# Phase 1 input loads on the sync queue: start-up order of the first loads, context prefetched one batch ahead, and the matching loop split in `steps`

A Trainium2 kernel in raw Bass, reviewed for correctness before it was run.

## The reference

~~~python
import numpy as np
import jax
import jax.numpy as jnp
def _softmax(x, axis=-1):
    return jax.nn.softmax(x, axis=axis)
def _gelu(x):
    return jax.nn.gelu(x, approximate=True)
def _silu(x):
    return jax.nn.silu(x)
def _sigmoid(x):
    return jax.nn.sigmoid(x)
def _layernorm(x, axis=-1, eps=1e-05):
    m = jnp.mean(x, axis=axis, keepdims=True)
    v = jnp.var(x, axis=axis, keepdims=True)
    return (x - m) / jnp.sqrt(v + eps)
def _scatter_add(tgt, idx, src, axis=0):
    return tgt.at[idx].add(src)
def _segment_sum(src, seg, n):
    return jax.ops.segment_sum(src, seg, n)
kernel_name = 'mk_flamingo_gated_d1_seqx_r2_793fd1'
def setup_inputs(seed: int=0):
    np.random.seed(seed)
    _w = jnp.asarray
    def _rec_inputs():
        import jax
        import jax.numpy as jnp
        _rk = jax.random.key(seed)
        x = 4.136e-05 + 0.9999 * jax.random.normal(jax.random.fold_in(_rk, 1), (4, 1024, 1024), jnp.float32)
        _lenS = 1024 - jax.random.randint(jax.random.fold_in(_rk, 7), (4,), 0, max(1, 1024 // 4) + 1, jnp.int32)
        _lenS2 = 1024 - jax.random.randint(jax.random.fold_in(_rk, 8), (4,), 0, max(1, 1024 // 4) + 1, jnp.int32)
        _ctx_1024P = jax.random.normal(jax.random.fold_in(_rk, 11), (4, 16, 512), jnp.float32)
        _ctx_1024c = jax.random.dirichlet(jax.random.fold_in(_rk, 511), 0.3 * jnp.ones((16,), jnp.float32), (4, 1024))
        _ctx_1024t = jnp.einsum('bsk,bkd->bsd', _ctx_1024c, _ctx_1024P)
        _ctx_1024t = _ctx_1024t * jax.lax.rsqrt(jnp.mean(jnp.square(_ctx_1024t)) + 1e-12) * 0.953939
        ctx_1024 = -0.000292821 + 1.00034 * (_ctx_1024t + 0.3 * jax.random.normal(jax.random.fold_in(_rk, 611), (4, 1024, 512), jnp.float32))
        _g = jax.random.normal(jax.random.fold_in(_rk, 9001), (2, 1), jnp.float32)
        _g = jnp.sign(_g) * jnp.maximum(jnp.abs(_g), 1.0) + (_g == 0) * 1.0
        g_xattn = _g[0]
        g_ffn = _g[1]
        return (x, ctx_1024, g_xattn, g_ffn)
    x, ctx_1024, g_xattn, g_ffn = _rec_inputs()
    def _L0_xattn_setup():
        import jax, jax.numpy as jnp
        import numpy as np
        import math
        B, L, DM = (2, 1024, 512)
        DS, DC, EXP = (16, 4, 2)
        DI = EXP * DM
        DR = math.ceil(DM / 16)
        DT_MIN, DT_MAX, DT_FLOOR = (0.001, 0.1, 0.0001)
        def _ssm_forward(hidden_states, z, in_proj_w, conv_w, conv_b, x_proj_w, dt_proj_w, dt_proj_b, A_log, D):
            b = hidden_states.shape[0]
            x = jnp.einsum('ed,bld->bel', in_proj_w, hidden_states)
            xp = jnp.pad(x, ((0, 0), (0, 0), (DC - 1, 0)))
            xc = jax.lax.conv_general_dilated(xp, conv_w[:, None, :], window_strides=(1,), padding='VALID', dimension_numbers=('NCH', 'OIH', 'NCH'), feature_group_count=DI)
            u = jax.nn.silu(xc + conv_b[None, :, None])
            x_dbl = jnp.einsum('ke,bel->bkl', x_proj_w, u)
            dt_lo = x_dbl[:, :DR]
            Bm = x_dbl[:, DR:DR + DS]
            Cm = x_dbl[:, DR + DS:]
            delta = jax.nn.softplus(jnp.einsum('er,brl->bel', dt_proj_w, dt_lo) + dt_proj_b[None, :, None])
            A = -jnp.exp(A_log)
            def step(state, xs):
                d_t, B_t, C_t, u_t = xs
                dA = jnp.exp(d_t[..., None] * A)
                state = state * dA + (d_t * u_t)[..., None] * B_t[:, None, :]
                y_t = jnp.einsum('ben,bn->be', state, C_t)
                return (state, y_t)
            xs = (jnp.moveaxis(delta, -1, 0), jnp.moveaxis(Bm, -1, 0), jnp.moveaxis(Cm, -1, 0), jnp.moveaxis(u, -1, 0))
            state0 = jnp.zeros((b, DI, DS), delta.dtype)
            _, ys = jax.lax.scan(step, state0, xs)
            y = jnp.moveaxis(ys, 0, -1)
            y = y + D[None, :, None] * u
            y = y * jax.nn.silu(z)
            return jnp.swapaxes(y, 1, 2)
        key = jax.random.key(seed)
        ks = jax.random.split(key, 8)
        hidden_states = jax.random.normal(ks[0], (B, L, DM), jnp.float32)
        z = jax.random.normal(ks[1], (B, DI, L), jnp.float32)
        in_proj_w = jax.random.normal(ks[2], (DI, DM), jnp.float32) * DM ** (-0.5)
        conv_w = jax.random.normal(ks[3], (DI, DC), jnp.float32) * DC ** (-0.5)
        conv_b = jnp.zeros((DI,), jnp.float32)
        x_proj_w = jax.random.normal(ks[4], (DR + 2 * DS, DI), jnp.float32) * DI ** (-0.5)
        dt_std = DR ** (-0.5)
        dt_proj_w = jax.random.uniform(ks[5], (DI, DR), jnp.float32, -dt_std, dt_std)
        dt = jnp.exp(jax.random.uniform(ks[6], (DI,), jnp.float32) * (math.log(DT_MAX) - math.log(DT_MIN)) + math.log(DT_MIN))
        dt = jnp.clip(dt, DT_FLOOR)
        dt_proj_b = dt + jnp.log(-jnp.expm1(-dt))
        A_log = jnp.log(jnp.broadcast_to(jnp.arange(1, DS + 1, dtype=jnp.float32), (DI, DS)))
        D = jnp.ones((DI,), jnp.float32)
        return dict(hidden_states=hidden_states, z=z, in_proj_w=in_proj_w, conv_w=conv_w, conv_b=conv_b, x_proj_w=x_proj_w, dt_proj_w=dt_proj_w, dt_proj_b=dt_proj_b, A_log=A_log, D=D)
    _L0_xattn_all = _L0_xattn_setup()
    _L0_xattn_in = {k: v for k, v in _L0_xattn_all.items() if k in ('in_proj_w', 'conv_w', 'conv_b', 'x_proj_w', 'dt_proj_w', 'dt_proj_b', 'A_log', 'D')}
    del _L0_xattn_all
    def _L0_ffn_setup():
        import jax, jax.numpy as jnp
        import numpy as np
        E = 32
        K = 4
        G = 4
        TG = 2
        H = 1024
        F = 512
        FS = 1024
        SCALE = 2.0
        B, S = (2, 512)
        N = B * S
        CAP = 2 * (N * K // E)
        def _gate(x, gate_w, gate_bias):
            logits = x @ gate_w.T
            scores = jax.nn.sigmoid(logits)
            sc = scores + gate_bias
            n = x.shape[0]
            grp = sc.reshape(n, G, E // G)
            group_scores = jax.lax.top_k(grp, 2)[0].sum(-1)
            _, gidx = jax.lax.top_k(group_scores, TG)
            gmask = jnp.zeros((n, G), sc.dtype).at[jnp.arange(n)[:, None], gidx].set(1.0)
            smask = jnp.repeat(gmask, E // G, axis=1)
            tmp = jnp.where(smask > 0, sc, 0.0)
            _, topk_idx = jax.lax.top_k(tmp, K)
            topk_w = jnp.take_along_axis(scores, topk_idx, axis=1)
            topk_w = topk_w / (topk_w.sum(-1, keepdims=True) + 1e-20)
            return (topk_idx, topk_w * SCALE)
        def _moe(x, topk_idx, topk_w, w1, w2, w3):
            n = x.shape[0]
            flat_e = topk_idx.reshape(-1)
            oh = jax.nn.one_hot(flat_e, E, dtype=jnp.int32)
            pos = (jnp.cumsum(oh, axis=0) * oh).sum(-1) - 1
            keep = pos < CAP
            slot = jnp.where(keep, pos, CAP)
            x_rep = jnp.repeat(x, K, axis=0)
            buf = jnp.zeros((E, CAP, H), x.dtype).at[flat_e, slot].set(x_rep, mode='drop')
            h = jax.nn.silu(jnp.einsum('ech,ehf->ecf', buf, w1)) * jnp.einsum('ech,ehf->ecf', buf, w3)
            ob = jnp.einsum('ecf,efh->ech', h, w2)
            y = ob[flat_e, jnp.minimum(slot, CAP - 1)]
            y = jnp.where(keep[:, None], y, 0.0)
            return (y.reshape(n, K, H) * topk_w[:, :, None]).sum(1)
        key = jax.random.key(seed)
        ks = jax.random.split(key, 9)
        w = 0.02
        return {'hidden_states': jax.random.normal(ks[0], (B, S, H), jnp.float32), 'gate_w': jax.random.normal(ks[1], (E, H), jnp.float32) * w, 'gate_bias': jax.random.normal(ks[2], (E,), jnp.float32) * w, 'w1': jax.random.normal(ks[3], (E, H, F), jnp.float32) * w, 'w2': jax.random.normal(ks[4], (E, F, H), jnp.float32) * w, 'w3': jax.random.normal(ks[5], (E, H, F), jnp.float32) * w, 'shared_gate': jax.random.normal(ks[6], (H, FS), jnp.float32) * w, 'shared_up': jax.random.normal(ks[7], (H, FS), jnp.float32) * w, 'shared_down': jax.random.normal(ks[8], (FS, H), jnp.float32) * w}
    _L0_ffn_all = _L0_ffn_setup()
    _L0_ffn_in = {k: v for k, v in _L0_ffn_all.items() if k in ('gate_w', 'gate_bias', 'w1', 'w2', 'w3', 'shared_gate', 'shared_up', 'shared_down')}
    del _L0_ffn_all
    return {'x': x, 'ctx_1024': ctx_1024, 'g_xattn': g_xattn, 'g_ffn': g_ffn, 'L0_xattn_in_proj_w': _L0_xattn_in['in_proj_w'], 'L0_xattn_conv_w': _L0_xattn_in['conv_w'], 'L0_xattn_conv_b': _L0_xattn_in['conv_b'], 'L0_xattn_x_proj_w': _L0_xattn_in['x_proj_w'], 'L0_xattn_dt_proj_w': _L0_xattn_in['dt_proj_w'], 'L0_xattn_dt_proj_b': _L0_xattn_in['dt_proj_b'], 'L0_xattn_A_log': _L0_xattn_in['A_log'], 'L0_xattn_D': _L0_xattn_in['D'], 'L0_ffn_gate_w': _L0_ffn_in['gate_w'], 'L0_ffn_gate_bias': _L0_ffn_in['gate_bias'], 'L0_ffn_w1': _L0_ffn_in['w1'], 'L0_ffn_w2': _L0_ffn_in['w2'], 'L0_ffn_w3': _L0_ffn_in['w3'], 'L0_ffn_shared_gate': _L0_ffn_in['shared_gate'], 'L0_ffn_shared_up': _L0_ffn_in['shared_up'], 'L0_ffn_shared_down': _L0_ffn_in['shared_down']}
def reference(x, ctx_1024, g_xattn, g_ffn, L0_xattn_in_proj_w, L0_xattn_conv_w, L0_xattn_conv_b, L0_xattn_x_proj_w, L0_xattn_dt_proj_w, L0_xattn_dt_proj_b, L0_xattn_A_log, L0_xattn_D, L0_ffn_gate_w, L0_ffn_gate_bias, L0_ffn_w1, L0_ffn_w2, L0_ffn_w3, L0_ffn_shared_gate, L0_ffn_shared_up, L0_ffn_shared_down):
    import jax
    import jax.numpy as jnp
    def _L0_xattn_ref(hidden_states, z, in_proj_w, conv_w, conv_b, x_proj_w, dt_proj_w, dt_proj_b, A_log, D):
        import jax, jax.numpy as jnp
        import numpy as np
        import math
        B, L, DM = (2, 1024, 512)
        DS, DC, EXP = (16, 4, 2)
        DI = EXP * DM
        DR = math.ceil(DM / 16)
        DT_MIN, DT_MAX, DT_FLOOR = (0.001, 0.1, 0.0001)
        def _ssm_forward(hidden_states, z, in_proj_w, conv_w, conv_b, x_proj_w, dt_proj_w, dt_proj_b, A_log, D):
            b = hidden_states.shape[0]
            x = jnp.einsum('ed,bld->bel', in_proj_w, hidden_states)
            xp = jnp.pad(x, ((0, 0), (0, 0), (DC - 1, 0)))
            xc = jax.lax.conv_general_dilated(xp, conv_w[:, None, :], window_strides=(1,), padding='VALID', dimension_numbers=('NCH', 'OIH', 'NCH'), feature_group_count=DI)
            u = jax.nn.silu(xc + conv_b[None, :, None])
            x_dbl = jnp.einsum('ke,bel->bkl', x_proj_w, u)
            dt_lo = x_dbl[:, :DR]
            Bm = x_dbl[:, DR:DR + DS]
            Cm = x_dbl[:, DR + DS:]
            delta = jax.nn.softplus(jnp.einsum('er,brl->bel', dt_proj_w, dt_lo) + dt_proj_b[None, :, None])
            A = -jnp.exp(A_log)
            def step(state, xs):
                d_t, B_t, C_t, u_t = xs
                dA = jnp.exp(d_t[..., None] * A)
                state = state * dA + (d_t * u_t)[..., None] * B_t[:, None, :]
                y_t = jnp.einsum('ben,bn->be', state, C_t)
                return (state, y_t)
            xs = (jnp.moveaxis(delta, -1, 0), jnp.moveaxis(Bm, -1, 0), jnp.moveaxis(Cm, -1, 0), jnp.moveaxis(u, -1, 0))
            state0 = jnp.zeros((b, DI, DS), delta.dtype)
            _, ys = jax.lax.scan(step, state0, xs)
            y = jnp.moveaxis(ys, 0, -1)
            y = y + D[None, :, None] * u
            y = y * jax.nn.silu(z)
            return jnp.swapaxes(y, 1, 2)
        return _ssm_forward(hidden_states, z, in_proj_w, conv_w, conv_b, x_proj_w, dt_proj_w, dt_proj_b, A_log, D)
    def _L0_ffn_ref(hidden_states, gate_w, gate_bias, w1, w2, w3, shared_gate, shared_up, shared_down):
        import jax, jax.numpy as jnp
        import numpy as np
        E = 32
        K = 4
        G = 4
        TG = 2
        H = 1024
        F = 512
        FS = 1024
        SCALE = 2.0
        B, S = (2, 512)
        N = B * S
        CAP = 2 * (N * K // E)
        def _gate(x, gate_w, gate_bias):
            logits = x @ gate_w.T
            scores = jax.nn.sigmoid(logits)
            sc = scores + gate_bias
            n = x.shape[0]
            grp = sc.reshape(n, G, E // G)
            group_scores = jax.lax.top_k(grp, 2)[0].sum(-1)
            _, gidx = jax.lax.top_k(group_scores, TG)
            gmask = jnp.zeros((n, G), sc.dtype).at[jnp.arange(n)[:, None], gidx].set(1.0)
            smask = jnp.repeat(gmask, E // G, axis=1)
            tmp = jnp.where(smask > 0, sc, 0.0)
            _, topk_idx = jax.lax.top_k(tmp, K)
            topk_w = jnp.take_along_axis(scores, topk_idx, axis=1)
            topk_w = topk_w / (topk_w.sum(-1, keepdims=True) + 1e-20)
            return (topk_idx, topk_w * SCALE)
        def _moe(x, topk_idx, topk_w, w1, w2, w3):
            n = x.shape[0]
            flat_e = topk_idx.reshape(-1)
            oh = jax.nn.one_hot(flat_e, E, dtype=jnp.int32)
            pos = (jnp.cumsum(oh, axis=0) * oh).sum(-1) - 1
            keep = pos < CAP
            slot = jnp.where(keep, pos, CAP)
            x_rep = jnp.repeat(x, K, axis=0)
            buf = jnp.zeros((E, CAP, H), x.dtype).at[flat_e, slot].set(x_rep, mode='drop')
            h = jax.nn.silu(jnp.einsum('ech,ehf->ecf', buf, w1)) * jnp.einsum('ech,ehf->ecf', buf, w3)
            ob = jnp.einsum('ecf,efh->ech', h, w2)
            y = ob[flat_e, jnp.minimum(slot, CAP - 1)]
            y = jnp.where(keep[:, None], y, 0.0)
            return (y.reshape(n, K, H) * topk_w[:, :, None]).sum(1)
        b, s, h = hidden_states.shape
        x = hidden_states.reshape(-1, h)
        topk_idx, topk_w = _gate(x, gate_w, gate_bias)
        out = _moe(x, topk_idx, topk_w, w1, w2, w3)
        shared = jax.nn.silu(x @ shared_gate) * (x @ shared_up) @ shared_down
        return (out + shared).reshape(b, s, h)
    x = x + jnp.tanh(g_xattn[0]) * _L0_xattn_ref(ctx_1024, _layernorm(x, axis=-1), L0_xattn_in_proj_w, L0_xattn_conv_w, L0_xattn_conv_b, L0_xattn_x_proj_w, L0_xattn_dt_proj_w, L0_xattn_dt_proj_b, L0_xattn_A_log, L0_xattn_D)
    x = x + jnp.tanh(g_ffn[0]) * _L0_ffn_ref(_layernorm(x, axis=-1), L0_ffn_gate_w, L0_ffn_gate_bias, L0_ffn_w1, L0_ffn_w2, L0_ffn_w3, L0_ffn_shared_gate, L0_ffn_shared_up, L0_ffn_shared_down)
    return x
_drawn_inputs = setup_inputs
def setup_inputs(seed=0):
    import zlib
    import numpy as np
    out = dict(_drawn_inputs(seed))
    spreads = {'L0_xattn_conv_b': (0.0, 0.1), 'L0_xattn_D': (1.0, 0.2)}
    factors = {'L0_xattn_dt_proj_w': 4.68}
    for name, (base, spread) in spreads.items():
        noise = np.random.default_rng([zlib.crc32(name.encode()), seed]).standard_normal(out[name].shape)
        drawn = base * np.exp(spread * noise) if base else spread * noise
        out[name] = jnp.asarray(drawn.astype(out[name].dtype))
    for name, factor in factors.items():
        out[name] = (out[name] * factor).astype(out[name].dtype)
    return out
~~~

## The kernel before

This version passed the check below.

Parts that the change does not touch are left out, as marked.

~~~python
from contextlib import ExitStack
import concourse.bass as bass
from concourse import mybir
P = 128
B, L, DM = 4, 1024, 512
DI, NST, DR, DC = 1024, 16, 32, 4
H, F, FS = 1024, 512, 1024
NE, TOPK, NG, TG = 32, 4, 4, 2
CAP = 2 * (2 * 512 * TOPK // NE)
NT = B * L
SCALE, EPS = 2.0, 1e-5
ET = DI // P
KD = DM // P
KH = H // P
TT = NT // P
ST = NE * CAP // P
TPE = CAP // P
HB = 512
NEWTON = 3
ROOT = 3 + 3 * NEWTON
CHOICE = 21
ROUTE = CHOICE + 5
DROPPED = 1 << 16
ALU = mybir.AluOpType
ACT = mybir.ActivationFunctionType
F32 = mybir.dt.float32
F32R = mybir.dt.float32r
I32 = mybir.dt.int32
U32 = mybir.dt.uint32
AX = mybir.AxisListType.X
def after(eng, sem, value):
    if isinstance(value, int):
        if value > 0:
            eng.wait_ge(sem, value)
    else:
        assert value.min_val > 0
        eng.wait_ge(sem, value)
def turns(eng, n, body, last=False, first=1):
    for i in range(first):
        body(i)
    with eng.Fori(first, n - last) as i:
        body(i)
    if last:
        body(n - 1)
class Semaphores(list):
    def __init__(self, nc, ctx):
        self.nc = nc
        ctx.callback(self.give_back)
    def give_back(self):
        self.nc.clear_and_free_semaphores(self)
        self.nc.all_engine_barrier()
    def __call__(self, name):
        self.append(self.nc.alloc_semaphore(name))
        return self[-1]
class Steps:
    def __init__(self, eng, sem, per):
        self.eng, self.sem, self.per, self.n, self.turn = eng, sem, per, 0, 0
    def start(self, turn):
        self.turn, self.n = turn, 0
    def resume(self, turn, n):
        self.turn, self.n = turn, n
    def end(self):
        assert self.n == self.per, (self.n, self.per)
    def then(self, ins, gate=None):
        ins.then_inc(self.sem, 1)
        self.n += 1
        self.eng.wait_ge(self.sem, self.turn * self.per + self.n)
        if gate is not None:
            self.eng.sem_inc(gate, 1)
def inverse_root(st, dve, y, var, tmp):
    st.then(dve.tensor_scalar(tmp[:, 0:1], var, EPS, None, ALU.add))
    st.then(dve.tensor_scalar(tmp[:, 1:2].bitcast(I32), tmp[:, 0:1].bitcast(I32), 1, None, ALU.arith_shift_right))
    st.then(dve.tensor_scalar(y.bitcast(I32), tmp[:, 1:2].bitcast(I32), -1.0, float(0x5F3759DF), ALU.mult, ALU.add))
    for _ in range(NEWTON):
        st.then(dve.scalar_tensor_tensor(out=tmp[:, 1:2], in0=y, scalar=y, in1=tmp[:, 0:1], op0=ALU.mult, op1=ALU.mult))
        st.then(dve.tensor_scalar(tmp[:, 1:2], tmp[:, 1:2], -0.5, 1.5, ALU.mult, ALU.add))
        st.then(dve.tensor_tensor(y, y, tmp[:, 1:2], ALU.mult))
def mamba_inputs(nc, io, dr):
    with ExitStack() as ctx:
        sb = lambda name, shape, dt=F32: ctx.enter_context(nc.sbuf_tensor(name, shape, dt))
        sem = Semaphores(nc, ctx)
        DT, LOG, SR = ET + 2, ET + 4, 4
        w_in = sb("w_in", [P, KD, DI])
        w_x = sb("w_x", [P, ET, DR + 2 * NST])
        w_dt = sb("w_dt", [DR, DI])
        conv_w = sb("conv_w", [P, ET, DC])
        conv_b = sb("conv_b", [P, ET])
        dt_b = sb("dt_b", [P, ET])
        a_neg = sb("a_neg", [P, ET, NST + 1])
        ctxT = sb("ctxT", [P, 2 * KD * L])
        xpad = sb("xpad", [P, 2, L + DC])
        conv = sb("conv", [P, 2, L])
        u = sb("u", [P, 2 * ET * L])
        xd = sb("xd", [DR + 2 * NST, L])
        ebuf = sb("ebuf", [P, SR, L])
        rbuf = sb("rbuf", [P, SR, L])
        lbuf = sb("lbuf", [P, SR, L])
        cbuf = sb("cbuf", [P, 2, L])
        xz = sb("xz", [P, 2, L])
        stats = sb("stats", [P, 12])
        mv = sb("mv", [P, 2])
        rstd = sb("rstd", [P, 2, 2])
        root = sb("root", [P, 2])
        psX = [ctx.enter_context(nc.psum_tensor(f"psX{i}", [P, L], F32)) for i in range(2)]
        psT = ctx.enter_context(nc.psum_tensor("psT", [P, L], F32))
        psD = ctx.enter_context(nc.psum_tensor("psD", [DR + 2 * NST, L], F32))
        s_w = sem("p1_weights")
        s_first = sem("p1_first_operands")
        s_w2 = sem("p1_in_proj_rest")
        s_ctx = sem("p1_ctx_loaded")
        s_pad0 = sem("p1_padding_zero")
        s_psx = sem("p1_psum_full")
        s_pad = sem("p1_xpad_full")
        s_conv = sem("p1_conv_done")
        s_u = sem("p1_u_ready")
        s_xp = sem("p1_xproj_done")
        s_xd = sem("p1_xd_ready")
        s_xdst = sem("p1_xd_stored")
        s_dt = sem("p1_step_sizes")
        s_abs = sem("p1_abs_done")
        s_exp = sem("p1_exp_done")
        s_ln = sem("p1_ln_done")
        s_cor = sem("p1_correction")
        s_lc = sem("p1_log1p")
        s_dl = sem("p1_delta")
        s_du = sem("p1_du")
        s_st = [sem(f"p1_delta_stored{i}") for i in range(SR)]
        s_ust = [sem(f"p1_u_stored{i}") for i in range(ET)]
        s_xz = [sem(f"p1_xz_loaded{i}") for i in range(2)]
        s_z = sem("p1_z_stats")
        s_sz = sem("p1_gate")
        s_szst = [sem(f"p1_gate_stored{i}") for i in range(2)]
        s_ch = sem("p1_dve_steps")
        s_gate = sem("p1_dve_gate")
        s_a = sem("p1_a")
        s_a2 = sem("p1_a2")
        s_ast = sem("p1_a_stored")
        s_cst = sem("p1_correction_steps")
        block = ctx.enter_context(nc.Block())
        def behind(b, et, lag):
            b, et = b + (et - lag) // ET, (et - lag) % ET
            if isinstance(b, int) and not 0 <= b < B:
                return None
            return b, et, b * ET + et
        def steps(eng, body):
            def batch(b):
                for et in range(ET):
                    body(b, et)
            batch(0)
            batch(1)
            with eng.Fori(2, B) as b:
                batch(b)
            batch(B)
            batch(B + 1)
        def on_tile(b, et, lag, do):
            tile = behind(b, et, lag)
            if tile is not None:
                do(*tile)
        def u_at(b, et, start=0, size=L):
            return u[:, bass.ds(((b % 2) * ET + et) * L + start, size)]
        def tail(q):
            return isinstance(q, int) and q >= B * ET - LOG
        def times_u(eng, b, et, q):
            eng.wait_ge(s_dl, q + 1)
            after(eng, s_du, q)
            eng.tensor_tensor(ebuf[:, et % SR, :], rbuf[:, et % SR, :], u_at(b, et), ALU.mult).then_inc(s_du, 1)
        @block.sync
        def _(sp):
            w_src = io["w_in"].rearrange("(k p) e -> p k e", p=P)
            ctx_src = io["ctxT"].rearrange("b (k p) l -> b p k l", p=P)
            ctx_at = lambda b: ctxT[:, bass.ds((b % 2) * KD * L, KD * L)].rearrange("p (k l) -> p k l", k=KD)
            sp.dma_start(w_in[:, :, 0:HB], w_src[:, :, 0:HB]).then_inc(s_first, 16)
            sp.dma_start(ctx_at(0)[:, :, 0:HB], ctx_src[0][:, :, 0:HB]).then_inc(s_first, 16)
            sp.dma_start(ctx_at(0)[:, :, HB:L], ctx_src[0][:, :, HB:L]).then_inc(s_ctx, 16)
            def load_ctx(b):
                after(sp, s_psx, (b - 1) * ET)
                sp.dma_start(ctx_at(b), ctx_src[b]).then_inc(s_ctx, 16)
            for dst, src in ((w_x[:], io["w_x"].rearrange("(t p) k -> p t k", p=P)), (w_dt[:], io["w_dt"]),
                             (conv_w[:], io["conv_w"].rearrange("(t p) k -> p t k", p=P)),
                             (conv_b[:], io["conv_b"]), (dt_b[:], io["dt_b"]),
                             (a_neg[:], io["a_log_d"].rearrange("(t p) k -> p t k", p=P))):
                sp.dma_start(dst, src).then_inc(s_w, 16)
            sp.dma_start(w_in[:, :, HB:DI], w_src[:, :, HB:DI]).then_inc(s_w2, 16)
            def load_x(b, et, q):
                after(sp, s_szst[et % 2], (b * (ET // 2) + et // 2) * 16)
                sp.dma_start(xz[:, et % 2, :], io["x"][b, et * P:(et + 1) * P, :]).then_inc(s_xz[et % 2], 16)
            def store_gate(b, et, q):
                sp.wait_ge(s_sz, q + 1)
                sp.dma_start(dr["sz"][q], xz[:, et % 2, :]).then_inc(s_szst[et % 2], 16)
            def store_u(b, et, q):
                sp.wait_ge(s_u, q + 1)
                sp.dma_start(dr["u"][q], u_at(b, et)).then_inc(s_ust[et], 16)
            def store_bc(b):
                sp.wait_ge(s_xd, b + 1)
                for c in range(2):
                    sp.dma_start(dr["bc"][b, :, c, :], xd[DR + c * NST:DR + (c + 1) * NST, :]).then_inc(s_xdst, 16)
            def store_steps(b, et, q):
                sp.wait_ge(s_dl, q + 1)
                sp.dma_start(dr["dl"][q], rbuf[:, et % SR, :]).then_inc(s_st[et % SR], 16)
                sp.wait_ge(s_du, q + 1)
                sp.dma_start(dr["du"][q], ebuf[:, et % SR, :]).then_inc(s_st[et % SR], 16)
            def step(b, et):
                if et == 0 and not (isinstance(b, int) and not 0 < b < B):
                    load_ctx(b)
                on_tile(b, et, 0, load_x)
                on_tile(b, et, 1, store_gate)
                on_tile(b, et, 2, store_u)
                if et == 4 and not (isinstance(b, int) and not 0 < b <= B):
                    store_bc(b - 1)
                on_tile(b, et, LOG + 2, store_steps)
            steps(sp, step)
            sp.wait_ge(s_a2, 1)
            sp.dma_start(dr["a"].rearrange("t p n -> p t n"), a_neg[:]).then_inc(s_ast, 16)
            sp.wait_ge(s_ast, 16)
            sp.wait_ge(s_xdst, 32 * B)
            for s in s_ust:
                sp.wait_ge(s, 16 * B)
            for s in s_st:
                sp.wait_ge(s, 32 * B * ET // SR)
            for s in s_szst:
                sp.wait_ge(s, 16 * B * ET // 2)
        @block.tensor
        def _(pe):
            pe.wait_ge(s_first, 32)
            def in_proj(b, et, q):
                start = isinstance(b, int) and b == 0
                if et == 0 and not start:
                    pe.wait_ge(s_ctx, b * 16 + 16)
                if start and et == HB // P:
                    pe.wait_ge(s_w2, 16)
                after(pe, s_pad, q - 1)
                for hb in range(2):
                    if start and et == 0 and hb == 1:
                        pe.wait_ge(s_ctx, 16)
                    for k in range(KD):
                        mm = pe.matmul(psX[et % 2][:, hb * HB:(hb + 1) * HB], w_in[:, k, et * P:(et + 1) * P],
                                       ctxT[:, bass.ds((b % 2) * KD * L + k * L + hb * HB, HB)],
                                       start=(k == 0), stop=(k == KD - 1))
                mm.then_inc(s_psx, 1)
            def dt_proj(b, et, q):
                if et == 0:
                    pe.wait_ge(s_xd, b + 1)
                after(pe, s_abs, q)
                for hb in range(2):
                    mm = pe.matmul(psT[:, hb * HB:(hb + 1) * HB], w_dt[:, et * P:(et + 1) * P],
                                   xd[0:DR, hb * HB:(hb + 1) * HB], start=True, stop=True)
                mm.then_inc(s_dt, 1)
            def x_proj(b, et, q):
                pe.wait_ge(s_u, q + 1)
                if et == 0:
                    after(pe, s_xd, b)
                for hb in range(2):
                    mm = pe.matmul(psD[:, hb * HB:(hb + 1) * HB], w_x[:, et, :], u_at(b, et, hb * HB, HB),
                                   start=(et == 0), stop=(et == ET - 1))
                mm.then_inc(s_xp, 1)
            def step(b, et):
                on_tile(b, et, 0, in_proj)
                if isinstance(b, int) and b == 0 and et == 1:
                    pe.wait_ge(s_w, 16 * 6)
                on_tile(b, et, DT, dt_proj)
                on_tile(b, et, 2, x_proj)
            steps(pe, step)
        @block.scalar
        def _(act):
            act.wait_ge(s_w, 16 * 6)
            act.activation(a_neg[:, :, 0:NST], a_neg[:, :, 0:NST], ACT.Exp).then_inc(s_a, 1)
            act.wait_ge(s_pad0, 1)
            def low_rank(b):
                act.wait_ge(s_xp, b * ET + ET)
                after(act, s_xdst, b * 32)
                act.activation(xd[:, :], psD[:, :], ACT.Copy).then_inc(s_xd, 1)
            def u_silu(b, et, q):
                act.wait_ge(s_conv, q + 1)
                after(act, s_ust[et], b * 16)
                after(act, s_du, q - 2 * ET + 2)
                act.activation(u_at(b, et), conv[:, et % 2, :], ACT.Silu).then_inc(s_u, 1)
            def z_silu(b, et, q):
                act.wait_ge(s_z, q + 1)
                act.activation(xz[:, et % 2, :], xz[:, et % 2, :], ACT.Silu, bias=rstd[:, et % 2, 1:2],
                               scale=rstd[:, et % 2, 0:1]).then_inc(s_sz, 1)
            def pad(b, et, q):
                act.wait_ge(s_psx, q + 1)
                after(act, s_conv, q - 1)
                act.activation(xpad[:, et % 2, DC - 1:DC - 1 + L], psX[et % 2][:, :], ACT.Copy).then_inc(s_pad, 1)
            def softplus(b, et, q):
                act.wait_ge(s_dt, q + 1)
                after(act, s_st[et % SR], (b * (ET // SR) + et // SR) * 32)
                act.activation(rbuf[:, et % SR, :], psT[:, :], ACT.Relu, bias=dt_b[:, et:et + 1])
                act.activation(ebuf[:, et % SR, :], psT[:, :], ACT.Abs, bias=dt_b[:, et:et + 1]).then_inc(s_abs, 1)
                if et % 2:
                    act.wait_ge(s_abs, q + 1)
                    for e in (et - 1, et):
                        act.activation(ebuf[:, e % SR, :], ebuf[:, e % SR, :], ACT.Exp, scale=-1.0).then_inc(s_exp, 1)
                    act.wait_ge(s_exp, q + 1)
                    after(act, s_dl, q - SR + 1)
                    for e in (et - 1, et):
                        act.activation(lbuf[:, e % SR, :], ebuf[:, e % SR, :], ACT.Ln, bias=1.0).then_inc(s_ln, 1)
            def step(b, et):
                if et == 2 and not (isinstance(b, int) and not 0 < b <= B):
                    low_rank(b - 1)
                on_tile(b, et, 0, pad)
                on_tile(b, et, 1, u_silu)
                on_tile(b, et, 0, z_silu)
                on_tile(b, et, DT, softplus)
            steps(act, step)
        @block.vector
        def _(dve):
            dve.memset(xpad[:, :, 0:DC - 1], 0.0).then_inc(s_pad0, 1)
            st = Steps(dve, s_ch, 5 + ROOT)
            cs = Steps(dve, s_cst, 1)
            def gate_stats(b, et, q):
                st.start(q)
                dve.wait_ge(s_xz[et % 2], (b * (ET // 2) + et // 2) * 16 + 16)
                dve.bn_stats(stats[:, 0:6], xz[:, et % 2, 0:HB])
                st.then(dve.bn_stats(stats[:, 6:12], xz[:, et % 2, HB:L]), s_gate)
                st.then(dve.bn_aggr(mv[:, :], stats[:, :]))
                after(dve, s_sz, q - 1)
                inverse_root(st, dve, rstd[:, et % 2, 0:1], mv[:, 1:2], root)
                dve.scalar_tensor_tensor(out=rstd[:, et % 2, 1:2], in0=mv[:, 0:1], scalar=-1.0,
                                         in1=rstd[:, et % 2, 0:1], op0=ALU.mult, op1=ALU.mult).then_inc(s_z, 1)
            def convolve(b, et, q):
                dve.wait_ge(s_pad, q + 1)
                after(dve, s_u, q - 1)
                c = conv[:, et % 2, :]
                st.then(dve.tensor_scalar(c, xpad[:, et % 2, 0:L], conv_w[:, et, 0:1], conv_b[:, et:et + 1],
                                          ALU.mult, ALU.add))
                for k in range(1, DC - 1):
                    st.then(dve.scalar_tensor_tensor(out=c, in0=xpad[:, et % 2, k:k + L], scalar=conv_w[:, et, k:k + 1],
                                                     in1=c, op0=ALU.mult, op1=ALU.add))
                dve.scalar_tensor_tensor(out=c, in0=xpad[:, et % 2, DC - 1:DC - 1 + L],
                                         scalar=conv_w[:, et, DC - 1:DC], in1=c, op0=ALU.mult,
                                         op1=ALU.add).then_inc(s_conv, 1)
                st.end()
            def correction(b, et, q):
                cs.start(q)
                dve.wait_ge(s_exp, q + 1)
                after(dve, s_lc, q - 1)
                c = cbuf[:, et % 2, :]
                cs.then(dve.tensor_scalar(c, ebuf[:, et % SR, :], 1.0, 1.0, ALU.add, ALU.subtract))
                dve.tensor_tensor(c, ebuf[:, et % SR, :], c, ALU.subtract).then_inc(s_cor, 1)
            def step(b, et):
                on_tile(b, et, 0, gate_stats)
                if isinstance(b, int) and b == 0 and et == 0:
                    dve.wait_ge(s_a, 1)
                    dve.tensor_scalar(a_neg[:, :, 0:NST], a_neg[:, :, 0:NST], -1.0, None, ALU.mult).then_inc(s_a2, 1)
                on_tile(b, et, LOG, correction)
                on_tile(b, et, LOG + 1, lambda b, et, q: times_u(dve, b, et, q) if tail(q) else None)
                on_tile(b, et, 0, convolve)
            steps(dve, step)
        @block.gpsimd
        def _(pool):
            def delta(b, et, q):
                pool.wait_ge(s_ln, q + 1)
                pool.wait_ge(s_cor, q + 1)
                e = et % SR
                pool.tensor_tensor(lbuf[:, e, :], lbuf[:, e, :], cbuf[:, et % 2, :], ALU.add).then_inc(s_lc, 1)
                pool.wait_ge(s_lc, q + 1)
                pool.tensor_tensor(rbuf[:, e, :], rbuf[:, e, :], lbuf[:, e, :], ALU.add).then_inc(s_dl, 1)
                if not tail(q):
                    times_u(pool, b, et, q)
            steps(pool, lambda b, et: on_tile(b, et, LOG, delta))
def selective_scan(nc, io, dr):
    with ExitStack() as ctx:
        sb = lambda name, shape, dt=F32: ctx.enter_context(nc.sbuf_tensor(name, shape, dt))
        sem = Semaphores(nc, ctx)
        NU = B * ET
        HR, IR = 4, 4
        HALF = ET // 2
        GATED, SPREAD, COPIED, SKIPPED = 1, (3, 6), 10, 10
        ident = sb("ident2", [P, P])
        skip = sb("skip", [P, P])
        gate = sb("gate2", [P, 1])
        bc = sb("bc", [P, NST, 2, L])
        ad = sb("ad", [P, 2, NST + 1])
        dl = sb("dl", [P, 2, L])
        du = sb("du", [P, 2, L])
        ut = sb("ut", [P, L])
        sz = sb("szt", [P, L])
        xl = sb("xl", [P, ET, P])
        xo = sb("xo", [P, ET, P])
        dbu = sb("dbu", [P, IR, L])
        h = sb("h", [P, HR, L])
        hc = sb("hc", [P, 2, L])
        yt = sb("yt", [P, L])
        da = [ctx.enter_context(nc.psum_tensor(f"da{i}", [P, L], F32)) for i in range(2)]
        psy = ctx.enter_context(nc.psum_tensor("psy", [P, L], F32))
        pst = ctx.enter_context(nc.psum_tensor("pst", [P, ET, P], F32))
        s_c = sem("p2_constants")
        s_gate = sem("p2_gate")
        s_bc = [sem(f"p2_bc_loaded{n}") for n in range(NST)]
        s_ld = [sem(f"p2_unit_loaded{i}") for i in range(2)]
        s_ut = sem("p2_u_loaded")
        s_szl = sem("p2_silu_loaded")
        s_xl = sem("p2_x_loaded")
        s_xst = sem("p2_x1_stored")
        s_da = sem("p2_decay")
# ... lines 397 to 406 left out
        def _(sp):
# ... lines 408 to 417 left out
            for n in range(NST):
                load_bc(0, n)
                if n == NST // 2:
                    sp.dma_start(ut[:], dr["u"][0]).then_inc(s_ut, 16)
            def batch(b):
                for et in range(ET):
                    i = b * ET + et
                    known = isinstance(b, int)
                    first, final, last_batch = known and i == 0, known and i == NU - 1, known and b == B - 1
                    after(sp, s_scan, i * NST)
                    if not final:
                        load_steps(i + 1, (et + 1) % 2)
                    for n in range(NST):
# ... lines 431 to 433 left out
                        if n == SPREAD[1]:
                            after(sp, s_tr, 2 * i)
                            sp.dma_start(xl[:], io["x"][b].rearrange("(t p) (e c) -> e p t c", p=P, c=P)[et])\
                                .then_inc(s_xl, 16)
                        if n == COPIED and not first:
# ... lines 439 to 442 left out
                        if et == ET - 1 and not last_batch:
                            sp.wait_ge(s_hc, i * NST + n + 1)
                            load_bc(b + 1, n)
            turns(sp, B, batch, last=True)
            store(NU - 1, B - 1, ET - 1)
            sp.wait_ge(s_xst, 16 * NU)
        @block.scalar
        def _(act):
            act.dma_start(gate[:], io["g_x"].partition_broadcast(P)).then_inc(s_c, 16)
            act.dma_start(ident[:], io["ident"]).then_inc(s_c, 16)
            act.wait_ge(s_c, 32)
            act.activation(gate[:], gate[:], ACT.Tanh).then_inc(s_gate, 1)
# ... lines 455 to 458 left out
            def pair(j):
                for par in range(2):
                    i = j * 2 + par
                    first = isinstance(j, int) and i == 0
                    act.wait_ge(s_ld[par], j * 48 + 48)
                    for n in range(NST):
# ... lines 465 to 486 left out
        def _(dve):
# ... lines 488 to 497 left out
            def pair(j):
                for par in range(2):
                    i = j * 2 + par
                    first = isinstance(j, int) and i == 0
                    for n in range(NST):
                        dve.wait_ge(s_da, i * NST + n + 1)
# ... lines 504 to 518 left out
        def _(pe):
# ... lines 520 to 529 left out
            def pair(j):
                for par in range(2):
                    i = j * 2 + par
                    first = isinstance(j, int) and i == 0
                    for n in range(NST):
                        if n == 0:
# ... lines 536 to 552 left out
def shared_pass(nc, io, dr, part, slots, weights, out=None):
    route = part == 0
    with ExitStack() as ctx:
        nm = lambda name: f"{name}_s{part}"
        sb = lambda name, shape, dt=F32: ctx.enter_context(nc.sbuf_tensor(nm(name), shape, dt))
        ps = lambda name, shape: ctx.enter_context(nc.psum_tensor(nm(name), shape, F32))
        named = Semaphores(nc, ctx)
        sem = lambda name: named(nm(name))
        EG = NE // NG
        KF = HB // P
        WN = KH * HB
# ... lines 564 to 575 left out
        if route:
# ... lines 577 to 585 left out
            tok = sb("tok", [P, 2], I32)
            step = sb("token_step", [P, 1], I32)
            zero = sb("zero_table", [P, NE * CAP // P], I32)
            stats, mv, root, rstd = sb("stats", [P, 12]), sb("mv", [P, 2]), sb("root", [P, 2]), sb("rstd", [P, 1])
# ... lines 590 to 602 left out
        SUMS = TOPK + 1
        halves = (slice(0, WN // 2), slice(WN // 2, WN))
        NC = 8 if route else 2
# ... lines 606 to 635 left out
        def split(j, par):
            t = j * 2 + par
            i = isinstance(t, int)
            return t, i and t == 0, i and t < 2, i and t == TT - 1
        @block.sync
        def _(sp):
            consts = [(gate[:], io["g_f"].partition_broadcast(P)), (ident[:], io["ident"])]
            if route:
                consts += [(tri[:], io["tri"]), (iota[:], io["iota"].partition_broadcast(P)),
                           (lower[:].rearrange("p a b -> p (a b)"), io["lower"].partition_broadcast(P)),
                           (bias[:], io["gate_b"].partition_broadcast(P)), (tok[:], io["tok"]),
                           (gw[:], io["gate_w"].rearrange("(k p) e -> p k e", p=P))]
            for dst, src in consts:
                sp.dma_start(dst, src).then_inc(s_c, 16)
# ... lines 650 to 655 left out
            cols = slice(part * HB, (part + 1) * HB)
            for m, src in enumerate((io["w_sg"][:, cols], io["w_su"][:, cols], io["w_sd"][cols, :])):
                blocks = (KF if m == 2 else KH) // 2
                for half in range(2):
# ... lines 660 to 686 left out
        if route:
            @block.gpsimd
            def _(pool):
                pool.memset(ones[:], 1.0)
                pool.memset(run[:], 0.0)
                pool.memset(step[:], 2 * P)
                pool.memset(zero[:], 0).then_inc(s_init, 1)
                pool.wait_ge(s_tab, 16)
                pool.wait_ge(s_c, 16 * NC)
                def pair(j):
                    for par in range(2):
                        t, first, early, last = split(j, par)
                        if not (isinstance(j, int) and j == 0):
                            pool.wait_ge(s_sct[par], j * 16 * TOPK)
                            pool.tensor_tensor(tok[:, par:par + 1], tok[:, par:par + 1], step[:], ALU.add).then_inc(s_tok, 1)
                            pool.wait_ge(s_tok, t - 1)
                        pool.wait_ge(s_slot, t + 1)
# ... lines 704 to 711 left out
        else:
            @block.gpsimd
            def _(pool):
# ... lines 715 to 717 left out
                def pair(j):
                    for par in range(2):
                        t = j * 2 + par
                        after(pool, s_sum, (t - 2) * SUMS + TOPK if not isinstance(t, int) or t >= 2 else 0)
                        pool.tensor_copy(si[:, par, :], slots[:, bass.ds(t * TOPK, TOPK)]).then_inc(s_si, 1)
                        pool.wait_ge(s_si, t + 1)
# ... lines 724 to 851 left out
        def _(dve):
            f32 = lambda ap: ap.bitcast(F32)
            XH = 4 if route else 2
# ... lines 855 to 986 left out
def experts(nc, io, dr):
    with ExitStack() as ctx:
        sb = lambda name, shape, dt=F32: ctx.enter_context(nc.sbuf_tensor(name, shape, dt))
        ps = lambda name, shape: ctx.enter_context(nc.psum_tensor(name, shape, F32))
        sem = Semaphores(nc, ctx)
        KF = F // P
        WN = KH * F
        IR, WR, XT = 4, 4, 4
# ... lines 995 to 1027 left out
        ROUNDS = [("h", 0, 0), ("x", 0, 0), ("x", 0, 1), ("h", 1, 0), ("x", 1, 0), ("x", 1, 1)]
        NR = len(ROUNDS)
        HEAD = 2 * TPE
        def rounds(e):
            last = isinstance(e, int) and e == NE - 1
            kept = [r for r in ROUNDS if r[0] == "h" or not last]
            return [(kind, t, hb, HEAD + e * NR + n, n % 2) for n, (kind, t, hb) in enumerate(kept)]
        def four(body):
            def turn(j):
                for x in range(XT):
                    body(j * XT + x, j, x)
            return turn
        @block.sync
        def _(sp):
# ... lines 1042 to 1044 left out
            def load_matrix(e, j, x, m):
                c = (3 * x + m) % 2
                after(sp, s_wlo, 3 * e + m - 1)
                src = (io["w1"], io["w3"], io["w2"])[m][e]
                sp.dma_start(raw[:, c, :].rearrange("p (k f) -> p k f", k=KF if m == 2 else KH),
                             src.rearrange("(k p) f -> p k f", p=P)).then_inc(s_raw[c], 16)
            for r in range(TPE):
                load_ids(r, r)
            load_matrix(0, 0, 0, 0)
            sp.dma_start(ident[:], io["ident"]).then_inc(s_c, 16)
            for r in range(TPE, IR):
                load_ids(r, r)
            load_matrix(0, 0, 0, 1)
            def expert(e, j, x):
                first, last = isinstance(e, int) and e == 0, isinstance(e, int) and e == NE - 1
                load_matrix(e, j, x, 2)
                if not last:
                    nj, nx = (j, x + 1) if x + 1 < XT else (j + 1, 0)
                    load_matrix(e + 1, nj, nx, 0)
                for t in range(TPE):
                    if not first:
                        sp.wait_ge(s_oa, TPE * (e - 1) + t + 1)
                        sp.wait_ge(s_ob, TPE * (e - 1) + t + 1)
                        sp.dma_start(dr["ob"].rearrange("(s p) h -> s p h", p=P)[TPE * (e - 1) + t], ob[:, t, :])\
                            .then_inc(s_obst[t], 16)
                if not (isinstance(e, int) and e + 2 >= NE):
                    for t in range(TPE):
                        sp.wait_ge(s_gat[t], e * 16 + 16)
# ... lines 1073 to 1084 left out
        def _(pool):
            def expert(e, j, x):
                for t in range(TPE):
                    pool.wait_ge(s_ids[(TPE * x + t) % IR], (e // 2) * 16 + 16)
                    if isinstance(e, int) and e < 2:
                        pool.wait_ge(s_tr, 2 * t + 2) if e else None
                    else:
# ... lines 1092 to 1099 left out
        def _(pe):
# ... lines 1101 to 1121 left out
            def expert(e, j, x):
                for m, dst, done, read in ((0, psG, s_g, s_sg), (1, psU, s_u, s_h)):
                    pe.wait_ge(s_wlo, 3 * e + m + 1)
                    for t in range(TPE):
                        if m == 0:
                            pe.wait_ge(s_tlo, (HEAD + (e - 1) * NR + (3 if t == 0 else 6)) if not (isinstance(e, int) and e == 0)
                                       else 2 * t + 2)
                        after(pe, read, TPE * (e - 1) + t + 1 if not (isinstance(e, int) and e == 0) else 0)
                        product(dst[t][:], [[xT[:, t, part, k, :] for part in range(2)] for k in range(KH)],
                                [weights_of(x, m, k, 0) for k in range(KH)], done)
# ... lines 1132 to 1143 left out
            turns(pe, NE // XT, four(expert), last=True)
        def splits(eng, e, step):
            for kind, t, hb, n, bank in rounds(e):
                dst = hT[:, t, :, :, :] if kind == "h" else xT[:, t, :, 4 * hb:4 * hb + 4, :]
                step(kind, t, n, bank, dst, e)
        @block.scalar
        def _(act):
            def head(kind, t, n, bank, dst, e):
                act.wait_ge(s_tr, n + 1)
                if kind == "h":
                    after(act, s_d, 4 * (e - 1) + 2 * t + 2 if not (isinstance(e, int) and e == 0) else 0)
                elif e is not None:
                    act.wait_ge(s_u, TPE * e + TPE)
                act.activation(dst[:, 0], psT[bank][:], ACT.Copy).then_inc(s_thi, 1)
            def matrix_head(e, j, x, m):
                c, slot = (3 * x + m) % 2, (3 * x + m) % WR
                act.wait_ge(s_raw[c], ((3 * e + m) // 2) * 16 + 16)
                if m == 0:
                    after(act, s_d, 4 * (e - 1) if not (isinstance(e, int) and e < 2) else 0)
                else:
                    after(act, (s_g, s_u)[m - 1], TPE * e)
# ... lines 1165 to 1169 left out
            def silu(e, t):
                act.wait_ge(s_g, TPE * e + t + 1)
                if not (isinstance(e, int) and e == 0):
                    act.wait_ge(s_tr, HEAD + (e - 1) * NR + (1 if t == 0 else 4))
                act.activation(sg[:, t, :], psG[t][:], ACT.Silu).then_inc(s_sg, 1)
            def expert(e, j, x):
                last = isinstance(e, int) and e == NE - 1
                nj, nx = (j, x + 1) if x + 1 < XT else (j + 1, 0)
                matrix_head(e, j, x, 2)
# ... lines 1179 to 1193 left out
        def _(dve):
# ... lines 1195 to 1205 left out
            def expert(e, j, x):
                last = isinstance(e, int) and e == NE - 1
                nj, nx = (j, x + 1) if x + 1 < XT else (j + 1, 0)
                matrix_rest(e, j, x, 2)
# ... lines 1210 to 1225 left out
def program(nc, io, out):
    dt = lambda name, shape, t=F32: nc.dram_tensor(name, shape, t, kind="Internal").ap()
# ... lines 1228 to 1230 left out
    dr["tab"] = dt("scratch_tab", (NE * CAP, 1), I32)
    mamba_inputs(nc, io, dr)
    selective_scan(nc, io, dr)
    with (nc.sbuf_tensor("slots", [P, TT * TOPK], I32) as slots, nc.sbuf_tensor("weights", [P, TT * TOPK], F32) as weights):
        shared_pass(nc, io, dr, 0, slots, weights)
        experts(nc, io, dr)
        shared_pass(nc, io, dr, 1, slots, weights, out)
def kernel(x, ctx_1024, g_xattn, g_ffn, L0_xattn_in_proj_w, L0_xattn_conv_w, L0_xattn_conv_b, L0_xattn_x_proj_w,
           L0_xattn_dt_proj_w, L0_xattn_dt_proj_b, L0_xattn_A_log, L0_xattn_D, L0_ffn_gate_w, L0_ffn_gate_bias,
           L0_ffn_w1, L0_ffn_w2, L0_ffn_w3, L0_ffn_shared_gate, L0_ffn_shared_up, L0_ffn_shared_down):
    import numpy as np
    import concourse.bacc as bacc
    from concourse.bass_utils import run_bass_kernel_spmd
    per_tile = lambda v: np.ascontiguousarray(np.asarray(v).reshape(-1, P).T)
# ... lines 1245 to 1256 left out
    io = {k: nc.dram_tensor("in_" + k, a.shape, mybir.dt.from_np(a.dtype), kind="ExternalInput").ap()
          for k, a in arrays.items()}
    out = nc.dram_tensor("out", (B, L, H), F32, kind="ExternalOutput").ap()
    program(nc, io, out)
    r = run_bass_kernel_spmd(nc, [{"in_" + k: a for k, a in arrays.items()}], core_ids=[0])
    return r.results[0]["out"]
~~~

## The change

The sync engine should have each batch's context in SBUF before the tensor engine reaches that batch. The load of batch b+1 is therefore issued at tile 1 of batch b, into the other half of `ctxT`, instead of at tile 0 of the batch that needs it. At the start, the first x tile goes out before the small weights so that the gate statistics can begin early, and the second half of the first context follows the weights. `steps` gains an `ahead` argument that takes the last batch out of the dynamic loop, so that the prefetch stops at a batch index known when the kernel is built.

~~~diff
--- before.py
+++ after.py
@@ -141,15 +141,17 @@
             b, et = b + (et - lag) // ET, (et - lag) % ET
             if isinstance(b, int) and not 0 <= b < B:
                 return None
             return b, et, b * ET + et
-        def steps(eng, body):
+        def steps(eng, body, ahead=0):
             def batch(b):
                 for et in range(ET):
                     body(b, et)
             batch(0)
             batch(1)
-            with eng.Fori(2, B) as b:
+            with eng.Fori(2, B - ahead) as b:
+                batch(b)
+            for b in range(B - ahead, B):
                 batch(b)
             batch(B)
             batch(B + 1)
         def on_tile(b, et, lag, do):
@@ -170,21 +172,23 @@
             ctx_src = io["ctxT"].rearrange("b (k p) l -> b p k l", p=P)
             ctx_at = lambda b: ctxT[:, bass.ds((b % 2) * KD * L, KD * L)].rearrange("p (k l) -> p k l", k=KD)
             sp.dma_start(w_in[:, :, 0:HB], w_src[:, :, 0:HB]).then_inc(s_first, 16)
             sp.dma_start(ctx_at(0)[:, :, 0:HB], ctx_src[0][:, :, 0:HB]).then_inc(s_first, 16)
-            sp.dma_start(ctx_at(0)[:, :, HB:L], ctx_src[0][:, :, HB:L]).then_inc(s_ctx, 16)
+            def load_x(b, et, q):
+                after(sp, s_szst[et % 2], (b * (ET // 2) + et // 2) * 16)
+                sp.dma_start(xz[:, et % 2, :], io["x"][b, et * P:(et + 1) * P, :]).then_inc(s_xz[et % 2], 16)
+            load_x(0, 0, 0)
             def load_ctx(b):
                 after(sp, s_psx, (b - 1) * ET)
+                sp.wait_ge(s_ctx, b * 16)
                 sp.dma_start(ctx_at(b), ctx_src[b]).then_inc(s_ctx, 16)
             for dst, src in ((w_x[:], io["w_x"].rearrange("(t p) k -> p t k", p=P)), (w_dt[:], io["w_dt"]),
                              (conv_w[:], io["conv_w"].rearrange("(t p) k -> p t k", p=P)),
                              (conv_b[:], io["conv_b"]), (dt_b[:], io["dt_b"]),
                              (a_neg[:], io["a_log_d"].rearrange("(t p) k -> p t k", p=P))):
                 sp.dma_start(dst, src).then_inc(s_w, 16)
+            sp.dma_start(ctx_at(0)[:, :, HB:L], ctx_src[0][:, :, HB:L]).then_inc(s_ctx, 16)
             sp.dma_start(w_in[:, :, HB:DI], w_src[:, :, HB:DI]).then_inc(s_w2, 16)
-            def load_x(b, et, q):
-                after(sp, s_szst[et % 2], (b * (ET // 2) + et // 2) * 16)
-                sp.dma_start(xz[:, et % 2, :], io["x"][b, et * P:(et + 1) * P, :]).then_inc(s_xz[et % 2], 16)
             def store_gate(b, et, q):
                 sp.wait_ge(s_sz, q + 1)
                 sp.dma_start(dr["sz"][q], xz[:, et % 2, :]).then_inc(s_szst[et % 2], 16)
             def store_u(b, et, q):
@@ -199,17 +203,18 @@
                 sp.dma_start(dr["dl"][q], rbuf[:, et % SR, :]).then_inc(s_st[et % SR], 16)
                 sp.wait_ge(s_du, q + 1)
                 sp.dma_start(dr["du"][q], ebuf[:, et % SR, :]).then_inc(s_st[et % SR], 16)
             def step(b, et):
-                if et == 0 and not (isinstance(b, int) and not 0 < b < B):
-                    load_ctx(b)
-                on_tile(b, et, 0, load_x)
+                if not (isinstance(b, int) and b == 0 and et == 0):
+                    on_tile(b, et, 0, load_x)
+                if et == 1 and not (isinstance(b, int) and b + 1 >= B):
+                    load_ctx(b + 1)
                 on_tile(b, et, 1, store_gate)
                 on_tile(b, et, 2, store_u)
                 if et == 4 and not (isinstance(b, int) and not 0 < b <= B):
                     store_bc(b - 1)
                 on_tile(b, et, LOG + 2, store_steps)
-            steps(sp, step)
+            steps(sp, step, ahead=1)
             sp.wait_ge(s_a2, 1)
             sp.dma_start(dr["a"].rearrange("t p n -> p t n"), a_neg[:]).then_inc(s_ast, 16)
             sp.wait_ge(s_ast, 16)
             sp.wait_ge(s_xdst, 32 * B)
~~~

## The check

The check is the build for the chip, then a run in the instruction-level simulator with its race detector on. The run must end, and the outputs must be finite and agree with the reference within bounds. The ways it can end:

A. it passes
B. a data race: two accesses to the same memory (SBUF, PSUM or DRAM) that nothing orders, a PSUM bank conflict among them
C. a semaphore race: a wait that different increments can meet, or an increment or clear that is not ordered with a wait and can change what the wait sees
D. deadlock or hang: instructions wait on each other for ever, whether the build finds the cycle, the simulator stops, or the run times out
E. NaN or inf turns up in an output or on the way
F. wrong values: finite, but they differ from the reference by more than the check allows
G. a read of memory that was never written or still holds another tile's data, or an access out of bounds
H. the build refuses the kernel: no space, an operand or instruction that the hardware rules do not allow, or a check of the builder such as low-precision accumulation
I. the chip stops the program with an error

## The review, before the run

**Context buffer reuse (`ctxT`, two halves by `b % 2`).** The load of batch n overwrites the half that batch n-2 used. `load_ctx(n)` still waits with `after(sp, s_psx, (b - 1) * ET)`, so n=2 needs 8 and n=3 needs 16. These are exactly the `in_proj` increments through batches 0 and 1. Batch 1 has no earlier user of its half, and the value 0 means no wait. Safe.

**Coverage of the loads.** The sync engine runs batches 0 and 1, then `Fori(2, 3)` with one trip, then 3 as an integer, then 4 and 5.
- `load_ctx(b + 1)` at `et == 1` gives 1, 2 and 3.
- Integer 3 and above is stopped by `b + 1 >= B`.
- The dynamic index is 2+1=3, inside `ctx_src`.
- The other engines keep `ahead=0`, where `range(4, 4)` is empty, and walk the same tiles.

**Counting on `s_ctx`.** The initial half load brings it to 16, and the three batch loads bring it to 32, 48 and 64. PE waits for 16 (batch 0, `hb == 1`) and then `b * 16 + 16` = 32, 48, 64.

The early prefetch could have put two DMAs on one semaphore in flight together. For n=1, the sync engine has by then waited for nothing else. The Trainium skill's DMA page warns that a later DMA's partial increments can then satisfy an earlier wait. The new `sp.wait_ge(s_ctx, b * 16)` closes this: n=1 starts only at 16, n=2 at 32, n=3 at 48. Each threshold is crossed by one DMA only. PE may still be ahead of its own wait when the next increments arrive. The count is then already past the threshold for the right reason.

**Deadlock.** At step (b,1) the sync engine blocks on `s_psx >= 8b`. One step earlier it passed `store_gate` for tile 8b-1, which needs `s_sz >= 8b`. The scalar engine runs `pad` of that tile before its `z_silu`, and `pad` waits for `s_psx >= 8b`. The `s_psx` wait is thus already met for b >= 1 and stalls nothing. The wait on `s_ctx` depends only on a DMA issued earlier. For n=1 it is the initial load, queued before `steps`.

**First x tile.** `load_x(0, 0, 0)` has threshold 0 and fills `xz[:, 0, :]`. The step skips only integer b=0, et=0, so it is loaded once. The next use of that slot is tile 2, behind `s_szst[0] >= 16`. Counts on `s_xz` do not change.

**First operands.** `s_first` still covers the first half of `w_in` and the first half of context 0, and PE waits for 32. The second half of context 0 and the rest of `w_in` have their own waits (`s_ctx` 16, `s_w2` 16). Reordering the second half of context 0 against the six small weights changes only time. `s_w` still reaches 96.

**Dynamic expressions.** `(b + 1) % 2`, `(b + 1 - 1) * ET` (minimum 16) and `(b + 1) * 16` are the same kinds of expression that `behind` already makes with b-1 and b-2. The assertion `value.min_val > 0` holds. If a one-value loop range folds to integers, every helper accepts integers.

**Batch 3 as integers.** `store_bc(2)`, the lag-14 stores (tiles 10 to 17) and the `s_szst` waits (192 to 240) equal the earlier dynamic values.

**Shapes, PSUM, numerics.** No tile, bank, dtype or arithmetic changes. Phase 1's tail waits on `s_ust`, `s_st`, `s_szst` and `s_xdst` keep their totals.

**Least trusted place.** The sharing of `s_ctx` between loads that now run ahead of PE's waits, together with the single-trip `Fori(2, 3)`, a form that the visible code did not use before. The first is closed by the added wait. The second should be an ordinary loop.

Chances: A 0.91, B 0.02, C 0.03, D 0.01, E 0.005, F 0.01, G 0.005, H 0.01, I 0.00.

Forecast: A.

## The result

The version passed the check.

## An earlier try

An earlier version of this change failed with a semaphore race:

~~~text
SemaphoreRace: PE (I-430) waits for semaphore $103 p1_ctx_loaded >= 16, which can be met by SP (I-61) (incremented it to 16) and also by SP (I-64) (incremented it to 32): on hardware the wait may pass after either.
~~~

From that version to this one:

~~~diff
--- before.py
+++ after.py
@@ -173,18 +173,19 @@
             ctx_at = lambda b: ctxT[:, bass.ds((b % 2) * KD * L, KD * L)].rearrange("p (k l) -> p k l", k=KD)
             sp.dma_start(w_in[:, :, 0:HB], w_src[:, :, 0:HB]).then_inc(s_first, 16)
             sp.dma_start(ctx_at(0)[:, :, 0:HB], ctx_src[0][:, :, 0:HB]).then_inc(s_first, 16)
             def load_x(b, et, q):
                 after(sp, s_szst[et % 2], (b * (ET // 2) + et // 2) * 16)
                 sp.dma_start(xz[:, et % 2, :], io["x"][b, et * P:(et + 1) * P, :]).then_inc(s_xz[et % 2], 16)
             load_x(0, 0, 0)
             def load_ctx(b):
                 after(sp, s_psx, (b - 1) * ET)
+                sp.wait_ge(s_ctx, b * 16)
                 sp.dma_start(ctx_at(b), ctx_src[b]).then_inc(s_ctx, 16)
             for dst, src in ((w_x[:], io["w_x"].rearrange("(t p) k -> p t k", p=P)), (w_dt[:], io["w_dt"]),
                              (conv_w[:], io["conv_w"].rearrange("(t p) k -> p t k", p=P)),
                              (conv_b[:], io["conv_b"]), (dt_b[:], io["dt_b"]),
                              (a_neg[:], io["a_log_d"].rearrange("(t p) k -> p t k", p=P))):
                 sp.dma_start(dst, src).then_inc(s_w, 16)
             sp.dma_start(ctx_at(0)[:, :, HB:L], ctx_src[0][:, :, HB:L]).then_inc(s_ctx, 16)
             sp.dma_start(w_in[:, :, HB:DI], w_src[:, :, HB:DI]).then_inc(s_w2, 16)
             def store_gate(b, et, q):
~~~

## Which parts matter

Each of these was run through the same check:

- the change without its part at lines 183 to 186 (from `sp.dma_start(w_in[:, :, HB:DI], w_src[:, :, HB:DI]).then_inc(s_w2, 16)`) of the kernel before: deadlocked ("DeadlockException: Deadlock detected! / simulate(): machine quiescent with 52 timeline(s) still parked — deadlock: /   core 0 I-1021: parked on SemWait { wait: SyncWait { sync_type: semaphore, id: 105, ant_name: Some("p1_psum_full"), wait_mode: sem_ge_imm, wait_value: Some(1), wait_reg: None }, receive_overhead_ns: 8 }")

## Why

**One semaphore, four loads.** `s_ctx` counts the second half of context 0 (to 16), then the loads of contexts 1, 2 and 3 (to 32, 48 and 64). PE waits for 16 at the second half of tile 0 with `pe.wait_ge(s_ctx, 16)`. It then waits for `b * 16 + 16`, that is 32, 48 and 64, at the first tile of each later batch.

**What ordered this before the change.** The load of context 1 stood at step (1, 0). `after(sp, s_psx, (b - 1) * ET)` gives 0 there, so it waited for nothing. The order came indirectly. By step (0, 7) the sync engine had passed `store_gate` for tile 6, which needs `s_sz >= 7`. The scalar engine reaches that count only after `pad` of tile 6, which needs `s_psx >= 7`. PE gets there only after its wait for 16.

**What the prefetch removed.** `load_ctx(b + 1)` at `et == 1` puts the load of context 1 at step (0, 1), ahead of that step's `store_gate`. At step (0, 0), `store_gate` has no tile. Up to that point the sync queue waits for no other engine, so two increments of `s_ctx` could be in flight together.

The earlier try failed on exactly this. PE's wait for 16 could be met by the increment to 16 or by the one to 32. The only difference from that version to this one is `sp.wait_ge(s_ctx, b * 16)`, so that line decides.

**Why one line covers all three loads.** Context n is issued only when the count has reached 16n: 16, 32 and 48. Each of PE's thresholds is therefore crossed by one load. PE may reach its wait after a later load has landed, but the threshold was already met by the right one. For loads 2 and 3 the `s_psx` wait alone does not give this order: `s_psx >= 8` shows that PE finished batch 0, not that it passed its wait for 32. No run tested those two alone.

**Reuse of the halves of `ctxT`.** Context 2 overwrites the half of context 0 and context 3 the half of context 1. The waits `s_psx >= 8` and `s_psx >= 16` match the last matmul group of batches 0 and 1. The new wait does not replace them, because it says that data arrived and not that PE has read it.

**The moved first load.** The load of context 0's second half left its old place for one behind the small weights. The run without lines 183 to 186 keeps the removal and drops the new place, so nothing brings `s_ctx` to 16.

In code order, the scalar engine's `pad` of tile 0 waits for `s_psx >= 1`. PE would give that increment after its second half, but stands before it at its wait for `s_ctx >= 16`. On the sync queue the first increment of `s_ctx` would now come from the load of context 1, which stands behind its own wait for 16. All three stay parked, and the tool's `p1_psum_full` with value 1 fits `pad` with q = 0. This run shows that the moved load is needed; it does not test the rest.

**The loop split.** A dynamic `b` skips the test `isinstance(b, int) and b + 1 >= B`. With `ahead=0` the loop would reach b = 3 and ask for `ctx_src[4]` (not run). `ahead=1` ends the dynamic range at 2 and makes batch 3 an integer.

**Not settled.** No run shows whether the change saves time, or what `ahead=1` and the early `load_x(0, 0, 0)` each contribute.

## On a chip

The pass does not show the chip's timing, and no chip run is shown. The Trainium skill's DMA page says that a load's engines add to the semaphore separately, so counts from two loads in flight can mix. By the code, context loads never overlap on `s_ctx`, which closes that path but says nothing of speed.

## The review in hindsight

The review was right, and the deciding step is its paragraph on `s_ctx`: "The early prefetch could have put two DMAs on one semaphore in flight together", followed by "n=1 starts only at 16, n=2 at 32, n=3 at 48". The earlier try confirms the first: without that wait the check reported PE's wait for 16 as open to two increments. The second follows from the code, and the pass agrees with it.

It also saw that the sync queue has no other wait before the load of context 1, and it showed with `store_gate` that the `s_psx` wait is already met when the queue reaches it.

One sentence is badly worded: "PE may still be ahead of its own wait". What matters is that PE may not yet have reached its wait when a later load lands, and that the count was reached by the right load first. The review also did not say that, in the kernel before, `store_gate` had given this order indirectly, which explains why the line became necessary.

## What to carry to other kernels

When a load moves earlier, list the waits that stood before it in its queue: one on another buffer may have been all that kept its semaphore's increments apart. If loads that share a counting semaphore can now be in flight together and a wait asks for less than their total, let each, for example, wait for the full count of the one before, or give each buffer its own semaphore. Keep the wait for the last reader as well, since arrival and release are separate facts. When a load is moved, check that it still stands exactly once and, in its own queue, ahead of every wait that needs its increment.
